# Residual add for the last slot tiles moved from GpSimd to the Vector engine, with the norm steps between Vector instructions rearranged

A Trainium2 kernel in raw Bass, reviewed for correctness before it was run.

## The reference

~~~python
import numpy as np
import jax
import jax.numpy as jnp
def _softmax(x, axis=-1):
    return jax.nn.softmax(x, axis=axis)
def _gelu(x):
    return jax.nn.gelu(x, approximate=True)
def _silu(x):
    return jax.nn.silu(x)
def _sigmoid(x):
    return jax.nn.sigmoid(x)
def _layernorm(x, axis=-1, eps=1e-05):
    m = jnp.mean(x, axis=axis, keepdims=True)
    v = jnp.var(x, axis=axis, keepdims=True)
    return (x - m) / jnp.sqrt(v + eps)
def _scatter_add(tgt, idx, src, axis=0):
    return tgt.at[idx].add(src)
def _segment_sum(src, seg, n):
    return jax.ops.segment_sum(src, seg, n)
kernel_name = 'mk_sandwich_d1_jaxref_r8_3201db'
def setup_inputs(seed: int=0):
    np.random.seed(seed)
    _w = jnp.asarray
    def _L0_attn_setup():
        import jax, jax.numpy as jnp
        import numpy as np
        NUM_HEADS = 16
        EMBED_DIM = 128
        def _linear_attention(x, Wq, bq, Wk, bk, Wv, bv, Wo, bo):
            B, S, D = x.shape
            H = NUM_HEADS
            hd = D // H
            v = (x @ Wv + bv).reshape(B, S, H, hd)
            q = (x @ Wq + bq).reshape(B, S, H, hd)
            k = (x @ Wk + bk).reshape(B, S, H, hd)
            q = jax.nn.elu(q) + 1.0
            k = jax.nn.elu(k) + 1.0
            qT = q.transpose(1, 0, 2, 3)
            kT = k.transpose(1, 0, 2, 3)
            vT = v.transpose(1, 0, 2, 3)
            s0 = jnp.zeros((B, H, hd, hd), dtype=x.dtype)
            z0 = jnp.zeros((B, H, hd), dtype=x.dtype)
            def step(carry, qkv):
                s, z = carry
                q_i, k_i, v_i = qkv
                s = s + jnp.einsum('bhd,bhm->bhdm', k_i, v_i)
                z = z + k_i
                qs = jnp.einsum('bhd,bhdm->bhm', q_i, s)
                qz = jnp.einsum('bhd,bhd->bh', q_i, z)[..., None]
                return ((s, z), qs / (qz + 1e-06))
            (_, _), values = jax.lax.scan(step, (s0, z0), (qT, kT, vT))
            values = values.transpose(1, 0, 2, 3).reshape(B, S, D)
            return values @ Wo + bo
        key = jax.random.key(seed)
        ks = jax.random.split(key, 6)
        B, S, D = (4, 256, EMBED_DIM)
        sc = 1.0 / np.sqrt(D)
        return {'x': jax.random.normal(ks[0], (B, S, D), dtype=jnp.float32), 'mask': jnp.ones((B, S), dtype=jnp.int32), 'Wq': jax.random.normal(ks[1], (D, D), dtype=jnp.float32) * sc, 'bq': jnp.zeros((D,), dtype=jnp.float32), 'Wk': jax.random.normal(ks[2], (D, D), dtype=jnp.float32) * sc, 'bk': jnp.zeros((D,), dtype=jnp.float32), 'Wv': jax.random.normal(ks[3], (D, D), dtype=jnp.float32) * sc, 'bv': jnp.zeros((D,), dtype=jnp.float32), 'Wo': jax.random.normal(ks[4], (D, D), dtype=jnp.float32) * sc, 'bo': jnp.zeros((D,), dtype=jnp.float32)}
    _L0_attn_in = _L0_attn_setup()
    def _L0_ffn_setup():
        import jax, jax.numpy as jnp
        import numpy as np
        E = 16
        H = 128
        F = 256
        TOP_K = 1
        B, S = (2, 128)
        key = jax.random.key(seed)
        ks = jax.random.split(key, 7)
        s = 0.02
        return {'hidden_states': jax.random.normal(ks[0], (B, S, H), jnp.float32), 'w_router': jax.random.normal(ks[1], (E, H), jnp.float32) * s, 'gate_up_proj': jax.random.normal(ks[2], (E, H, 2 * F), jnp.float32) * s, 'down_proj': jax.random.normal(ks[3], (E, F, H), jnp.float32) * s, 'w_gate': jax.random.normal(ks[4], (F, H), jnp.float32) * s, 'w_up': jax.random.normal(ks[5], (F, H), jnp.float32) * s, 'w_down': jax.random.normal(ks[6], (H, F), jnp.float32) * s}
    _L0_ffn_in = _L0_ffn_setup()
    _d = {'L0_attn_x': _L0_attn_in['x'], 'L0_attn_mask': _L0_attn_in['mask'], 'L0_attn_Wq': _L0_attn_in['Wq'], 'L0_attn_bq': _L0_attn_in['bq'], 'L0_attn_Wk': _L0_attn_in['Wk'], 'L0_attn_bk': _L0_attn_in['bk'], 'L0_attn_Wv': _L0_attn_in['Wv'], 'L0_attn_bv': _L0_attn_in['bv'], 'L0_attn_Wo': _L0_attn_in['Wo'], 'L0_attn_bo': _L0_attn_in['bo'], 'L0_ffn_w_router': _L0_ffn_in['w_router'], 'L0_ffn_gate_up_proj': _L0_ffn_in['gate_up_proj'], 'L0_ffn_down_proj': _L0_ffn_in['down_proj'], 'L0_ffn_w_gate': _L0_ffn_in['w_gate'], 'L0_ffn_w_up': _L0_ffn_in['w_up'], 'L0_ffn_w_down': _L0_ffn_in['w_down']}
    _x0 = _d['L0_attn_x']
    _d['L0_attn_x'] = jax.random.normal(jax.random.fold_in(jax.random.key(seed), 1), (16, 256, 128), dtype=_x0.dtype)
    del _x0
    return _d
def reference(L0_attn_x, L0_attn_mask, L0_attn_Wq, L0_attn_bq, L0_attn_Wk, L0_attn_bk, L0_attn_Wv, L0_attn_bv, L0_attn_Wo, L0_attn_bo, L0_ffn_w_router, L0_ffn_gate_up_proj, L0_ffn_down_proj, L0_ffn_w_gate, L0_ffn_w_up, L0_ffn_w_down):
    def _L0_attn_ref(x, mask, Wq, bq, Wk, bk, Wv, bv, Wo, bo):
        import jax, jax.numpy as jnp
        import numpy as np
        NUM_HEADS = 16
        EMBED_DIM = 128
        def _linear_attention(x, Wq, bq, Wk, bk, Wv, bv, Wo, bo):
            B, S, D = x.shape
            H = NUM_HEADS
            hd = D // H
            v = (x @ Wv + bv).reshape(B, S, H, hd)
            q = (x @ Wq + bq).reshape(B, S, H, hd)
            k = (x @ Wk + bk).reshape(B, S, H, hd)
            q = jax.nn.elu(q) + 1.0
            k = jax.nn.elu(k) + 1.0
            qT = q.transpose(1, 0, 2, 3)
            kT = k.transpose(1, 0, 2, 3)
            vT = v.transpose(1, 0, 2, 3)
            s0 = jnp.zeros((B, H, hd, hd), dtype=x.dtype)
            z0 = jnp.zeros((B, H, hd), dtype=x.dtype)
            def step(carry, qkv):
                s, z = carry
                q_i, k_i, v_i = qkv
                s = s + jnp.einsum('bhd,bhm->bhdm', k_i, v_i)
                z = z + k_i
                qs = jnp.einsum('bhd,bhdm->bhm', q_i, s)
                qz = jnp.einsum('bhd,bhd->bh', q_i, z)[..., None]
                return ((s, z), qs / (qz + 1e-06))
            (_, _), values = jax.lax.scan(step, (s0, z0), (qT, kT, vT))
            values = values.transpose(1, 0, 2, 3).reshape(B, S, D)
            return values @ Wo + bo
        return _linear_attention(x, Wq, bq, Wk, bk, Wv, bv, Wo, bo)
    def _L0_ffn_ref(hidden_states, w_router, gate_up_proj, down_proj, w_gate, w_up, w_down):
        import jax, jax.numpy as jnp
        import numpy as np
        E = 16
        H = 128
        F = 256
        TOP_K = 1
        B, S = (2, 128)
        b, s, h = hidden_states.shape
        x = hidden_states.reshape(-1, h)
        logits = x @ w_router.T
        _, top_idx = jax.lax.top_k(logits, TOP_K)
        mask = jax.nn.one_hot(top_idx, E, dtype=logits.dtype).sum(axis=1)
        scores = jax.nn.sigmoid(logits) * mask
        masked_inputs = scores.T[:, :, None] * x[None, :, :]
        gate_up = jnp.einsum('eth,ehf->etf', masked_inputs, gate_up_proj)
        gate, up = jnp.split(gate_up, 2, axis=-1)
        expert_out = jnp.einsum('etf,efh->eth', up * jax.nn.silu(gate), down_proj)
        shared = jax.nn.silu(x @ w_gate.T) * (x @ w_up.T) @ w_down.T
        out = shared + expert_out.sum(axis=0)
        return out.reshape(b, s, h)
    x = L0_attn_x
    x = x + _layernorm(_L0_attn_ref(_layernorm(x, axis=-1), L0_attn_mask, L0_attn_Wq, L0_attn_bq, L0_attn_Wk, L0_attn_bk, L0_attn_Wv, L0_attn_bv, L0_attn_Wo, L0_attn_bo), axis=-1)
    x = x + _layernorm(_L0_ffn_ref(_layernorm(x, axis=-1), L0_ffn_w_router, L0_ffn_gate_up_proj, L0_ffn_down_proj, L0_ffn_w_gate, L0_ffn_w_up, L0_ffn_w_down), axis=-1)
    return x
_drawn_inputs = setup_inputs
def setup_inputs(seed=0):
    import zlib
    import numpy as np
    out = dict(_drawn_inputs(seed))
    spreads = {'L0_attn_bq': (0.0, 0.4),
     'L0_attn_bk': (0.0, 0.464),
     'L0_attn_bv': (0.0, 0.1),
     'L0_attn_bo': (0.0, 0.1)}
    factors = {}
    for name, (base, spread) in spreads.items():
        noise = np.random.default_rng([zlib.crc32(name.encode()), seed]).standard_normal(out[name].shape)
        drawn = base * np.exp(spread * noise) if base else spread * noise
        out[name] = jnp.asarray(drawn.astype(out[name].dtype))
    for name, factor in factors.items():
        out[name] = (out[name] * factor).astype(out[name].dtype)
    return out
~~~

## The kernel before

This version passed the check below.

Parts that the change does not touch are left out, as marked.

~~~python
from contextlib import ExitStack
import concourse.bass as bass
from concourse import mybir
F32 = mybir.dt.float32
BF16 = mybir.dt.bfloat16
I32 = mybir.dt.int32
U32 = mybir.dt.uint32
ALU = mybir.AluOpType
ACT = mybir.ActivationFunctionType
AX = mybir.AxisListType.X
P = 128
EPS = 1e-5
EPS_DEN = 1e-6
RSQRT_MAGIC = float(0x5F3759DF)
def live(index, count):
    return not isinstance(index, int) or 0 <= index < count
def at_least(eng, sem, count):
    if not isinstance(count, int) or count > 0:
        eng.wait_ge(sem, count)
def run_steps(eng, body, first, lo, hi, last, unroll):
    assert (hi - lo) % unroll == 0
    for s in range(first, lo):
# ... lines 23 to 40 left out
def tiles(first, count=1):
    return bass.ds(first, count) if not isinstance(first, int) else slice(first, first + count)
def flat(ap):
    return ap.rearrange("p a b -> p (a b)")
class Series:
# ... lines 46 to 52 left out
def rstd_steps(nc, series, st, width, scratch, rs, nm):
# ... lines 54 to 57 left out
    yield series.done(tensor(t, mean_even, mean_odd, ALU.subtract))
    yield series.done(tensor(ve, sq_even, sq_odd, ALU.add))
    yield series.done(tensor(mean2, mean_even, mean_odd, ALU.add))
    series.wait()
    yield series.done(scalar(ve, ve, 1.0 / width, EPS, ALU.mult, ALU.add))
    yield series.done(fused(out=t, in0=t, scalar=0.25, in1=t, op0=ALU.mult, op1=ALU.mult))
    series.wait()
    yield series.done(tensor(ve, ve, t, ALU.add))
    series.wait()
    yield series.done(scalar(t.bitcast(I32), ve.bitcast(I32), 1, None, ALU.logical_shift_right))
    series.wait()
    yield series.done(scalar(y.bitcast(I32), t.bitcast(I32), -1.0, RSQRT_MAGIC, ALU.mult, ALU.add))
    for k in range(3):
        series.wait()
# ... lines 72 to 74 left out
        series.wait()
        yield series.done(fused(out=rs if k == 2 else y, in0=t, scalar=1.5, in1=y, op0=ALU.add, op1=ALU.mult))
    series.wait()
    yield fused(out=nm, in0=mean2, scalar=-0.5, in1=rs, op0=ALU.mult, op1=ALU.mult)
RSTD_STEPS = 17
ALLOC_STEPS = 18
# ... lines 81 to 84 left out
def build(nc, x, wq, wk, wv, wo, bq, bk, bv, bo, w_router_t, gate_up, down, w_gate_t, w_up_t, w_down_t, out):
    B, S, D = x.shape
    NH = 16
    HD = D // NH
    E = w_router_t.shape[1]
    F = w_gate_t.shape[1]
    FC = F // P
    NTOK = B * S
    NT = NTOK // P
    TPB = S // P
    ST = (NTOK + E * (P - 1)) // P
    GT = 4
    NG = NT // GT
    QUADS = -(-ST // 4)
    GD = GT * D
    KVW = NH * HD * HD
    assert D == P and TPB == 2 and NT % GT == 0
    RW = 2 * D + 4
    SCALE, SHIFT, TOKEN = 2 * D, 2 * D + 1, 2 * D + 2
    x_dram = x.rearrange("b s d -> (b s) d").rearrange("(t p) d -> p t d", p=P)
    out_rows = out.rearrange("b s d -> (b s) d")
    sorted_rows = nc.dram_tensor("sorted_rows", (ST * P, RW), F32, kind="Internal").ap()
    sorted_tiles = sorted_rows.rearrange("(j p) d -> p j d", p=P)
    cleared_rows = sorted_rows.rearrange("(p j) d -> p j d", p=P)
    with ExitStack() as ctx:
        def sb(name, shape, dt=F32):
            return ctx.enter_context(nc.sbuf_tensor(name, shape, dt))
        def sem(name):
            return ctx.enter_context(nc.semaphore(name))
# ... lines 114 to 134 left out
        bias_rows = sb("bias_rows", [P, 4 * D], BF16)
        rows = sb("rows", [P, ST, RW])
        stats = sb("stats", [P, NT, 6])
        rs1 = sb("rs1", [P, NT])
# ... lines 139 to 197 left out
        nmean3 = sb("nmean3", [P, 4])
        yn = sb("yn", [P, 4, D])
        token_i = sb("token_i", [P, ST], I32)
        bank = [ctx.enter_context(nc.psum_tensor(f"bank{i}", [P, 512], F32)) for i in range(8)]
        CHUNKS = [(0, 4), (4, 12), (12, NT)]
# ... lines 203 to 217 left out
        s_elu = sem("elu_halves_ready")
        s_v = sem("v_ready")
        s_qk = sem("qk_ready")
        s_kv = sem("kv_ready")
        s_z = sem("z_summed")
        s_s = sem("state_summed")
        s_chain = sem("attention_steps")
        s_att = sem("att_ready")
        s_att_t = sem("att_transposed")
        s_attT = sem("attT_ready")
        s_y = sem("y_projected")
        s_y_out = sem("y_stored")
        s_series2 = sem("norm_steps2")
        s_norm2 = sem("norms2_ready")
        s_x1 = sem("residual_added")
        s_ya = sem("attention_normed")
        s_xm = sem("xm_ready")
        s_xm_t = sem("xm_transposed")
        s_xmT = sem("xmT_ready")
        s_gu = sem("shared_gate_up")
        s_silu = sem("shared_silu")
        s_h = sem("shared_h")
        s_sh = sem("shared_down")
        s_sh_out = sem("shared_stored")
        s_logit = sem("logits_ready")
        s_top = sem("top_found")
        s_route = sem("routing_steps")
        s_chosen = sem("expert_chosen")
        s_rank = sem("ranks_counted")
        s_alloc = sem("allocation_steps")
        s_slot = sem("slots_ready")
        s_tanh = sem("half_tanh_ready")
        s_score = sem("score_ready")
        s_scale = sem("scales_ready")
        s_scattered = sem("rows_scattered")
        s_tile_rank = sem("tile_ranks_ready")
        s_tile_row = sem("tile_ranks_turned")
        s_experts = sem("tile_experts_ready")
        s_quad = [sem(f"quad_loaded{i}") for i in range(4)]
        s_loaded = sem("slot_quads_loaded")
        s_xs = sem("xs_ready")
        s_xs_t = sem("xs_transposed")
        s_xsT = sem("xsT_ready")
        s_wn = sem("expert_weights_copied")
        s_gue = sem("expert_gate_up")
        s_silue = sem("expert_silu")
        s_he = sem("expert_h_ready")
        s_de = sem("expert_down")
        s_sum = sem("ffn_summed")
        s_stats3 = sem("ffn_stats_ready")
        s_series3 = sem("norm_steps3")
        s_yn = sem("ffn_normed")
        s_fin = sem("output_ready")
        s_out = sem("output_stored")
        CH = 6
        SN = RSTD_STEPS + 1
        SQ = RSTD_STEPS + 1
        ps_qkv = [bank[0], bank[1]]
        ps_s = [(bank[2], bank[3]), (bank[4], bank[5])]
        ps_xT, ps_o = bank[6], bank[7]
        ps_t2, ps_r, ps_y2, ps_rank = bank[6], bank[0], bank[1], bank[7]
        ps_g, ps_u = [bank[2], bank[3]], [bank[4], bank[5]]
        ps_gue, ps_ye, ps_xs = [bank[2], bank[3]], [bank[0], bank[1]], bank[6]
        ps_turn = bank[5]
        block = ctx.enter_context(nc.Block())
        @block.sync
        def _(sp):
            for c, (t0, t1) in enumerate(CHUNKS):
                sp.dma_start(rows[:, t0:t1, 0:D], x_dram[:, t0:t1, :]).then_inc(s_x[c], 16)
                if c == 0:
                    for n, w in enumerate((wq, wk, wv)):
                        sp.dma_start(w_qkv[:, n * D:(n + 1) * D], w).then_inc(s_w, 16)
                    sp.dma_start(w_o[:], wo).then_inc(s_w, 16)
            sp.dma_start(w_r[:], w_router_t).then_inc(s_w2, 16)
            sp.dma_start(w_g[:], w_gate_t).then_inc(s_w2, 16)
            sp.dma_start(w_u[:], w_up_t).then_inc(s_w2, 16)
            sp.dma_start(w_d[:], w_down_t.rearrange("(c f) h -> f c h", f=P)).then_inc(s_w2, 16)
            sp.wait_ge(s_zero, 1)
            for j in range(0, ST, ST - NT):
                n = min(ST - NT, ST - j)
                sp.dma_start(cleared_rows[:, j:j + n, :], rows[:, NT:NT + n, :]).then_inc(s_cleared, 16)
            for e in range(0, E, 4):
                sp.dma_start(w_exp[:, e:e + 4, :],
                             gate_up[e:e + 4].rearrange("e h f -> h e f")).then_inc(s_wexp, 16)
                for c in range(FC):
                    sp.dma_start(w_exp_down[:, e:e + 4, c, :],
                                 down[e:e + 4, c * P:(c + 1) * P].rearrange("e f h -> f e h")).then_inc(s_wexp, 16)
            sp.wait_ge(s_scattered, 16 * NT)
            quads = [(q, min(q + 4, ST)) for q in range(0, ST, 4)]
            for n, (j0, j1) in enumerate(quads):
                if n >= 4:
                    sp.wait_ge(s_quad[n % 4], 16 * (n // 4))
                    sp.sem_inc(s_loaded, 1)
                sp.dma_start(rows[:, j0:j1, :], sorted_tiles[:, j0:j1, :]).then_inc(s_quad[n % 4], 16)
            for n in range(len(quads), len(quads) + 4):
                sp.wait_ge(s_quad[n % 4], 16 * (n // 4))
                sp.sem_inc(s_loaded, 1)
        @block.gpsimd
        def _(pool):
            for n, b in enumerate((bq, bk, bv, bo)):
                pool.dma_start(bias[:, n * D:(n + 1) * D],
                               b.rearrange("(o d) -> o d", o=1).to_broadcast([P, D])).then_inc(s_bias, 16)
            whole = dict(allow_small_or_imprecise_dtypes=True)
            nc.gpsimd.iota(col_index[:], [[1, P]], 0, 0, **whole).then_inc(s_iota, 1)
            nc.gpsimd.iota(row_index[:], [[0, 1]], 0, 1, **whole).then_inc(s_iota, 1)
            nc.gpsimd.iota(row_start[:], [[0, 1]], 0, P, **whole).then_inc(s_iota, 1)
            nc.gpsimd.memset(rows[:, NT:ST, :], 0.0).then_inc(s_zero, 1)
            nc.gpsimd.iota(rows[:, 0:NT, TOKEN], [[-P, NT]], NTOK, -1, **whole)
            nc.gpsimd.memset(rows[:, 0:NT, TOKEN + 1], 0.0)
            def step1(t, u):
                pool.wait_ge(s_qk, t + 1)
                pool.wait_ge(s_v, t + 1)
                at_least(pool, s_s, t - 2)
                k = qk[:, u, D:2 * D].rearrange("p (h o d) -> p h o d", h=NH, o=1).to_broadcast([P, NH, HD, HD])
                v = vv[:, u % 2, :].rearrange("p (h m o) -> p h m o", h=NH, o=1).to_broadcast([P, NH, HD, HD])
                nc.gpsimd.tensor_tensor(kv[:, u, :].rearrange("p (h m d) -> p h m d", h=NH, m=HD),
                                        k, v, ALU.mult).then_inc(s_kv, 1)
            run_steps(pool, step1, 0, 4, NT, NT, 4)
            for g in range(NG):
                u = g % 2
                own = slice(GT * g, GT * (g + 1))
                pool.wait_ge(s_tanh, g + 1)
                nc.gpsimd.tensor_scalar(score[:, u, :], half_tanh[:], 0.5, 0.5,
                                        ALU.mult, ALU.add).then_inc(s_score, 1)
                pool.wait_ge(s_score, g + 1)
                pos = slice(GT * (g + 1), GT * (g + 2))
                nc.gpsimd.tensor_tensor(rows[:, own, SCALE], rstd2[:, 0, pos], score[:, u, :],
                                        ALU.mult).then_inc(s_scale, 1)
                nc.gpsimd.tensor_tensor(rows[:, own, SHIFT], nmean2[:, 0, pos], score[:, u, :],
                                        ALU.mult).then_inc(s_scale, 1)
                pool.wait_ge(s_scale, 2 * g + 2)
                pool.wait_ge(s_sh_out, g + 1)
                pool.wait_ge(s_slot, g + 1)
                if g == 0:
                    pool.wait_ge(s_cleared, 16 * len(range(0, ST, ST - NT)))
                for t in range(GT * g, GT * (g + 1)):
                    nc.gpsimd.indirect_dma_start(
                        out=sorted_rows, out_offset=bass.IndirectOffsetOnAxis(ap=slot_i[:, t:t + 1], axis=0),
                        in_=rows[:, t, :], in_offset=None).then_inc(s_scattered, 16)
            for j in range(ST + 1):
                if j < ST:
                    r = flat(rows[:, j:j + 1, 0:D])
                    pool.wait_ge(s_yn, j + 1)
                    nc.gpsimd.tensor_tensor(r, r, yn[:, j % 4, :], ALU.add).then_inc(s_fin, 1)
                if j > 0:
                    pool.wait_ge(s_fin, j)
                    nc.gpsimd.indirect_dma_start(
                        out=out_rows, out_offset=bass.IndirectOffsetOnAxis(ap=token_i[:, j - 1:j], axis=0),
                        in_=rows[:, j - 1, 0:D], in_offset=None,
                        bounds_check=NTOK - 1, oob_is_err=False).then_inc(s_out, 16)
            pool.wait_ge(s_out, 16 * ST)
        @block.scalar
        def _(act):
            def step1(t, u):
                if live(t + 4, NT):
                    at = t + 4
                    act.wait_ge(s_norm1, len(CHUNKS) if not isinstance(t, int) else
                                1 + max(c for c, (t0, _) in enumerate(CHUNKS) if t0 <= at))
                    at_least(act, s_xn_t, t + 3)
                    nc.scalar.activation(xn[:, u % 2, :], flat(rows[:, tiles(at), 0:D]), ACT.Identity,
                                         bias=nm1[:, tiles(at)], scale=rs1[:, tiles(at)]).then_inc(s_xn, 1)
                if live(t + 3, NT):
                    act.wait_ge(s_xn_t, t + 4)
                    at_least(act, s_qkv, t + 2)
                    nc.scalar.copy(xnT[:, (u + 3) % 2, :], ps_xT[:, 0:D]).then_inc(s_xnT, 1)
                if live(t - 1, NT):
                    act.wait_ge(s_att_t, t)
                    at_least(act, s_y, t - 1)
                    nc.scalar.copy(attT[:], ps_o[:, 0:D]).then_inc(s_attT, 1)
                if live(t + 2, NT):
                    act.wait_ge(s_qkv, t + 3)
                    at_least(act, s_qk, t + 1)
                    nc.scalar.activation(ex[:, u % 2, :], ps_qkv[u % 2][:, 0:2 * D], ACT.Exp).then_inc(s_elu, 1)
                    nc.scalar.activation(rl[:, u % 2, :], ps_qkv[u % 2][:, 0:2 * D], ACT.Relu).then_inc(s_elu, 1)
                    at_least(act, s_kv, t + 1)
                    nc.scalar.copy(vv[:, u % 2, :], ps_qkv[u % 2][:, 2 * D:3 * D]).then_inc(s_v, 1)
                if live(t - 1, NT):
                    act.wait_ge(s_y, t)
                    nc.scalar.copy(flat(rows[:, tiles(t - 1), D:2 * D]), ps_o[:, D:2 * D]).then_inc(s_y_out, 1)
            def step2(s, u):
                if live(s, NG):
                    for f in range(FC):
                        act.wait_ge(s_gu, 2 * s + 1 + f)
                        at_least(act, s_h, 2 * s - 1 + f)
                        nc.scalar.activation(silu_g[:, f, :], ps_g[f][:], ACT.Silu).then_inc(s_silu, 1)
                if live(s + 1, NG):
                    act.wait_ge(s_xm_t, s + 2)
                    at_least(act, s_logit, s)
                    nc.scalar.copy(xmT[:, (u + 1) % 2, :], ps_t2[:]).then_inc(s_xmT, 1)
                if live(s + 3, NG):
                    act.wait_ge(s_norm2, s + 4)
                    for k in range(GT):
                        c = tiles(GT * (s + 3) + k)
                        ins = nc.scalar.activation(
                            ya[:, (u + 1) % 2, k * D:(k + 1) * D], flat(rows[:, c, D:2 * D]),
                            ACT.Identity, bias=nmean2[:, 1, c], scale=rstd2[:, 1, c])
                    ins.then_inc(s_ya, 1)
                if live(s + 2, NG):
                    act.wait_ge(s_norm2, s + 4)
                    at_least(act, s_xm_t, s + 1)
                    for k in range(GT):
                        c = tiles(GT * (s + 3) + k)
                        ins = nc.scalar.activation(
                            xm[:, u % 2, k * D:(k + 1) * D], flat(rows[:, tiles(GT * (s + 2) + k), 0:D]),
                            ACT.Identity, bias=nmean2[:, 0, c], scale=rstd2[:, 0, c])
                    ins.then_inc(s_xm, 1)
                if live(s, NG):
# ... lines 425 to 427 left out
                    act.wait_ge(s_sh, s + 1)
                    nc.scalar.copy(rows[:, tiles(GT * s, GT), D:2 * D],
                                   ps_y2[:].rearrange("p (t d) -> p t d", d=D)).then_inc(s_sh_out, 1)
            run_steps(act, step1, -4, 4, 28, NT - 1, 4)
# ... lines 432 to 438 left out
            def step3(q, u):
                j = 4 * q + u
                if live(j + 4, ST):
                    e = act.value_load(tile_expert[0:1, tiles(j + 4)], min_val=0, max_val=E - 1)
                    if u == 0:
                        act.wait_ge(s_loaded, q + 2)
                    at_least(act, s_xs_t, j + 3)
                    r = rows[:, tiles(j + 4), :]
                    nc.scalar.activation(xs[:, u % 2, :], flat(r[:, :, 0:D]), ACT.Identity,
                                         bias=flat(r[:, :, SHIFT:SHIFT + 1]),
                                         scale=flat(r[:, :, SCALE:SCALE + 1])).then_inc(s_xs, 1)
                if live(j + 3, ST):
                    act.wait_ge(s_xs_t, j + 4)
                    at_least(act, s_gue, j + 2)
                    nc.scalar.copy(xsT[:, (u + 1) % 2, :], ps_xs[:, 0:D]).then_inc(s_xsT, 1)
                if live(j + 2, ST):
                    act.wait_ge(s_gue, j + 3)
                    at_least(act, s_he, j + 1)
                    nc.scalar.activation(silu_e[:, u % 2, :], ps_gue[u % 2][:, 0:F], ACT.Silu).then_inc(s_silue, 1)
                if live(j + 4, ST):
                    nc.scalar.copy(w_now[:, u % 2, :], flat(w_exp[:, bass.ds(e, 1), :])).then_inc(s_wn, 1)
            run_quads(act, step3, -1, 1, 9, 12)
        @block.vector
        def _(dve):
# ... lines 463 to 465 left out
            def norm_chunk(c):
# ... lines 467 to 469 left out
                for t in range(t0, t1):
                    ins = nc.vector.bn_stats(stats[:, t, :], rows[:, t, 0:D])
                setup.done(ins)
                return rstd_steps(nc, setup, [stats[:, r, n] for n in range(6)], D,
# ... lines 474 to 485 left out
            nc.vector.tensor_scalar(from_last[:], col_index[:, 0:E], -1.0, float(E),
                                    ALU.mult, ALU.add).then_inc(s_const, 1)
            nc.vector.memset(taken[:, 1, :], 0.0)
            nc.vector.memset(room[:, 1, :], 0.0)
# ... lines 490 to 492 left out
            for n in range(3):
                src = bias if n == 0 else bias_left
                setup.done(nc.vector.tensor_copy(bias_part[:, n, :], src[:]))
                setup.wait()
# ... lines 497 to 501 left out
            def step1(t, u):
# ... lines 503 to 507 left out
                if live(t + 1, NT):
                    dve.wait_ge(s_elu, 2 * (t + 2))
                    n = (u + 1) % 4
                    nc.vector.scalar_tensor_tensor(out=qk[:, n, :], in0=ex[:, n % 2, :], scalar=1.0,
                                                   in1=rl[:, n % 2, :], op0=ALU.min, op1=ALU.add).then_inc(s_qk, 1)
                if live(t, NT):
                    dve.wait_ge(s_chain, CH * t + 1)
                    nc.vector.tensor_reduce(den[:], zq[:].rearrange("p (h d) -> p h d", h=NH), AX,
                                            ALU.add).then_inc(s_chain, 1)
                    dve.wait_ge(s_s, t + 1)
                    for half in range(2):
# ... lines 519 to 525 left out
                    dve.wait_ge(s_chain, CH * t + 2)
                    nc.vector.tensor_scalar(rden[:], den[:], EPS_DEN, None, ALU.add).then_inc(s_chain, 1)
                    dve.wait_ge(s_chain, CH * t + 3)
                    nc.vector.tensor_reduce(num[:], prod[:].rearrange("p (n d) -> p n d", d=HD), AX,
                                            ALU.add).then_inc(s_chain, 1)
                    dve.wait_ge(s_chain, CH * t + 4)
                    nc.vector.reciprocal(rden[:], rden[:]).then_inc(s_chain, 1)
# ... lines 533 to 538 left out
            def slot_steps(g, u):
# ... lines 540 to 546 left out
                totals = ps_rank[:, GT * E:(GT + 1) * E]
                yield sr.done(tensor(taken[:, now, :], taken[:, last, :], totals, ALU.add))
                yield sr.done(tensor(room_left[:], room[:, last, :], taken[:, last, :], ALU.subtract))
                yield sr.done(tensor(shift_taken[:], shift[:, last, :], taken[:, last, :], ALU.add))
                sr.wait()
                yield sr.done(fused(out=need[:], in0=taken[:, now, :], scalar=float(P - 1), in1=room[:, last, :],
                                    op0=ALU.add, op1=ALU.subtract))
                yield sr.done(tensor(in_new[:], ranks, wide(room_left[:]), ALU.is_ge))
                yield sr.done(tensor(slot_of[:], ranks, wide(shift_taken[:]), ALU.add))
                sr.wait()
                yield sr.done(scalar(need[:], need[:], 7, 7, ALU.logical_shift_right, ALU.logical_shift_left))
                sr.wait()
                yield sr.done(nc.vector.tensor_copy(grown[:], need[:]))
                sr.wait()
                yield sr.done(nc.vector.tensor_tensor_scan(given[:], ones[:, 0:E], grown[:], 0.0, ALU.mult, ALU.add))
                yield sr.done(tensor(room[:, now, :], room[:, last, :], grown[:], ALU.add))
                sr.wait()
                yield sr.done(scalar(ends[:, now, :], given[:], ends[:, last, E - 1:E], None, ALU.add))
                sr.wait()
                yield sr.done(tensor(shift_new[:], ends[:, now, :], room[:, now, :], ALU.subtract))
                yield nc.vector.tensor_copy(flat(all_ends[:, tiles(g), :]), ends[:, now, :])
                sr.wait()
                yield sr.done(tensor(shift_gain[:], shift_new[:], shift[:, last, :], ALU.subtract))
# ... lines 570 to 573 left out
                sr.wait()
                yield sr.done(tensor(slot_of[:], slot_of[:], in_new[:], ALU.add))
                yield tensor(shift[:, now, :], shift[:, last, :], moved[:], ALU.add)
                sr.wait()
                yield sr.done(tensor(slot_of[:], slot_of[:], chosen[:, now, :, :], ALU.mult))
                sr.wait()
                yield sr.done(nc.vector.tensor_reduce(slot[:], slot_of[:], AX, ALU.add))
                sr.wait()
                yield nc.vector.tensor_copy(slot_i[:, tiles(GT * g, GT)], slot[:]).then_inc(s_slot, 1)
# ... lines 583 to 607 left out
            def step2(s, u):
                alloc = slot_steps(s - 1, 1 - u) if live(s - 1, NG) else iter(())
                mains = h_and_choice_steps(s, u) if live(s, NG) else iter(())
                norm = Series(dve, s_series2, SN * (s + 3))
                if isinstance(s, int) and s < 0:
                    dve.wait_ge(s_y_out, NT if s == -1 else GT * (s + 4))
                for k in range(GT):
                    if live(s + 3, NG):
                        ins = nc.vector.bn_stats(stats2[:, 1, k, :], flat(rows[:, tiles(GT * (s + 3) + k), D:2 * D]))
                    if k > 1:
                        next(alloc, None)
                if live(s + 2, NG):
                    dve.wait_ge(s_ya, s + 3)
                    xg = rows[:, tiles(GT * (s + 2), GT), 0:D]
                    nc.vector.tensor_tensor(xg, xg, ya[:, u % 2, :].rearrange("p (t d) -> p t d", d=D),
                                            ALU.add).then_inc(s_x1, 1)
                    next(alloc, None)
                    dve.wait_ge(s_x1, s + 3)
                    nc.vector.memset(wait_taker[:], 0.0)
                    for k in range(GT):
                        ins = nc.vector.bn_stats(stats2[:, 0, k, :], flat(rows[:, tiles(GT * (s + 2) + k), 0:D]))
                        if k < GT - 1:
                            next(alloc, None), next(alloc, None)
                kinds = slice(0 if live(s + 2, NG) else 1, 2 if live(s + 3, NG) else 1)
                if kinds.start < kinds.stop:
                    norm.done(ins)
# ... lines 634 to 637 left out
                    for i, ins in enumerate(norms):
                        last = ins
                        next(alloc, None)
                        if i > 3 and i % 2 == 0:
                            next(mains, None)
                    last.then_inc(s_norm2, 1)
                for _ in alloc:
                    next(mains, None)
                for _ in mains:
                    pass
            step1(-1, 3)
            for c in range(1, len(CHUNKS)):
                finish(norm_chunk(c)).then_inc(s_norm1, 1)
                step1(c - 1, c - 1)
            run_steps(dve, step1, len(CHUNKS) - 1, 4, 28, NT - 2, 4)
            step2(-3, 1)
            step1(NT - 2, 2)
            step2(-2, 0)
            step1(NT - 1, 3)
            run_steps(dve, step2, -1, 1, 5, NG + 1, 2)
            dve.wait_ge(s_slot, NG)
            dve.wait_ge(s_iota, 3)
            setup.done(nc.vector.tensor_scalar(flat(passed[:]), flat(all_ends[:]), row_start[:], None, ALU.is_le))
            setup.wait()
            nc.vector.tensor_reduce(tile_rank[:], flat(passed[:]), AX, ALU.add).then_inc(s_tile_rank, 1)
            dve.wait_ge(s_tile_row, 1)
            setup.done(nc.vector.tensor_copy(tile_expert[:], ps_turn[0:1, 0:P]))
            setup.wait()
            nc.vector.tensor_scalar(tile_expert[:], tile_expert[:], E - 1, None, ALU.bitwise_and).then_inc(s_experts, 1)
            norms3 = {}
            def step3(q, u):
                j = 4 * q + u
                def norm_step(count=1):
                    for _ in range(count):
                        next(norms3["steps"], None)
                if u == 0 and live(q - 1, QUADS):
                    n = min(4, ST - 4 * (q - 1)) if isinstance(q, int) else 4
                    norm = Series(dve, s_series3, SQ * (q - 1))
                    norms3["n"] = n
                    norms3["steps"] = norm_quad(q, n, norm)
                elif u == 0:
                    norms3["steps"] = iter(())
                if live(j - 8, ST):
                    i = tiles(j - 8)
                    if u == 0:
                        dve.wait_ge(s_series3, SQ * (q - 1))
                    if live(j - 12, ST):
                        dve.wait_ge(s_fin, j - 11)
                    nc.vector.tensor_scalar(yn[:, u, :], flat(rows[:, i, D:2 * D]), rstd3[:, u:u + 1],
                                            nmean3[:, u:u + 1], ALU.mult, ALU.add).then_inc(s_yn, 1)
                if u:
                    norm_step()
                at_least(dve, s_sum, min(j, ST) if isinstance(j, int) else j)
                if live(j + 2, ST):
                    dve.wait_ge(s_silue, j + 3)
                    at_least(dve, s_de, j + 1)
                    nc.vector.tensor_tensor(hT_e[:, u % 2, :], silu_e[:, u % 2, :], ps_gue[u % 2][:, F:2 * F],
                                            ALU.mult).then_inc(s_he, 1)
                if live(j - 1, ST):
                    nc.vector.bn_stats(stats3[:, (u + 3) % 4, :],
                                       flat(rows[:, tiles(j - 1), D:2 * D])).then_inc(s_stats3, 1)
                norm_step()
                norm_step()
                if live(j, ST):
                    r = flat(rows[:, tiles(j), D:2 * D])
                    dve.wait_ge(s_de, j + 1)
                    nc.vector.tensor_tensor(r, ps_ye[u % 2][:, 0:D], r, ALU.add).then_inc(s_sum, 1)
                norm_step()
                if u == 3:
                    norm_step(20)
            def norm_quad(q, n, norm):
                dve.wait_ge(s_stats3, min(4 * q, ST) if isinstance(q, int) else 4 * q)
                for ins in rstd_steps(nc, norm, [stats3[:, 0:n, k] for k in range(6)], D,
                                      [scratch3[:, k, 0:n] for k in range(4)], rstd3[:, 0:n], nmean3[:, 0:n]):
                    last = ins
                    yield ins
                norm.done(last)
                c = tiles(4 * (q - 1), n)
                yield nc.vector.tensor_scalar(token_i[:, c], rows[:, c, TOKEN], -1.0, float(NTOK),
                                              ALU.mult, ALU.add)
            run_quads(dve, step3, -1, 3, 11, QUADS + 2)
        @block.tensor
        def _(pe):
            def step1(t, u):
                odd = u % 2 == 1
                if live(t + 3, NT):
                    pe.wait_ge(s_xn, t + 4)
                    at_least(pe, s_xnT, t + 3)
                    nc.tensor.transpose(ps_xT[:, 0:D], xn[:, (u + 3) % 2, :], ident[:]).then_inc(s_xn_t, 1)
                if live(t, NT):
                    pe.wait_ge(s_qk, t + 1)
                    pe.wait_ge(s_v, t + 1)
                    z = ps_qkv[u % 2][:, 3 * D:4 * D]
                    if odd:
                        nc.tensor.matmul(z, ones[:], qk[:, u - 1, D:2 * D], start=True, stop=False)
                    nc.tensor.matmul(z, upto[:], qk[:, u, D:2 * D], start=not odd, stop=True).then_inc(s_z, 1)
                    pe.wait_ge(s_kv, t + 1)
                    at_least(pe, s_chain, CH * (t - 2) + 3)
                    for half in range(2):
                        cols = slice(half * 512, (half + 1) * 512)
                        if odd:
                            nc.tensor.matmul(ps_s[1][half][:], ones[:], kv[:, u - 1, cols], start=True, stop=False)
                        ins = nc.tensor.matmul(ps_s[u % 2][half][:], upto[:], kv[:, u, cols],
                                               start=not odd, stop=True)
                    ins.then_inc(s_s, 1)
                if live(t - 1, NT):
                    pe.wait_ge(s_att, t)
                    at_least(pe, s_y_out, t - 1)
                    nc.tensor.transpose(ps_o[:, 0:D], att[:, (u + 1) % 2, :], ident[:]).then_inc(s_att_t, 1)
                if live(t + 2, NT):
                    pe.wait_ge(s_xnT, t + 3)
                    if isinstance(t, int) and t == -2:
                        pe.wait_ge(s_const, 10)
                        pe.wait_ge(s_w, 64)
                    at_least(pe, s_chain, CH * t + 1)
                    nc.tensor.matmul(ps_qkv[u % 2][:, 0:3 * D], ones_bf[:], bias_rows[:, 0:3 * D],
                                     start=True, stop=False)
                    nc.tensor.matmul(ps_qkv[u % 2][:, 0:3 * D], xnT[:, u % 2, :], w_qkv[:],
                                     start=False, stop=True).then_inc(s_qkv, 1)
                if live(t - 1, NT):
                    pe.wait_ge(s_attT, t)
                    nc.tensor.matmul(ps_o[:, D:2 * D], ones_bf[:], bias_rows[:, 3 * D:4 * D],
                                     start=True, stop=False)
                    nc.tensor.matmul(ps_o[:, D:2 * D], attT[:], w_o[:], start=False, stop=True).then_inc(s_y, 1)
            pe.wait_ge(s_const, 1)
# ... lines 763 to 815 left out
            def step3(q, u):
                j = 4 * q + u
                if live(j, ST):
                    e = pe.value_load(tile_expert[0:1, tiles(j)], min_val=0, max_val=E - 1)
                if live(j + 3, ST):
                    pe.wait_ge(s_xs, j + 4)
                    at_least(pe, s_xsT, j + 3)
                    nc.tensor.transpose(ps_xs[:, 0:D], xs[:, (u + 1) % 2, :], ident[:]).then_inc(s_xs_t, 1)
                if live(j + 2, ST):
                    pe.wait_ge(s_xsT, j + 3)
                    pe.wait_ge(s_wn, j + 3)
# ... lines 827 to 831 left out
                    ins.then_inc(s_gue, 1)
                if live(j, ST):
                    pe.wait_ge(s_he, j + 1)
                    at_least(pe, s_sum, j - 1)
                    for c in range(FC):
                        ins = nc.tensor.matmul(ps_ye[u % 2][:, 0:D], hT_e[:, u % 2, c * P:(c + 1) * P],
                                               flat(w_exp_down[:, bass.ds(e, 1), c, :]),
                                               start=c == 0, stop=c == FC - 1)
                    ins.then_inc(s_de, 1)
            pe.wait_ge(s_experts, 1)
            pe.wait_ge(s_wexp, 16 * (E // 4) * (1 + FC))
            run_quads(pe, step3, -1, 1, 9, QUADS)
_INS = ["x", "wq", "wk", "wv", "wo", "bq", "bk", "bv", "bo", "w_router_t", "gate_up", "down",
        "w_gate_t", "w_up_t", "w_down_t"]
def kernel(**inputs):
# ... lines 847 to 860 left out
    for name in _INS:
        a = np.ascontiguousarray(laid[name])
        arrays[f"in_{name}"] = a
        args.append(nc.dram_tensor(f"in_{name}", a.shape, mybir.dt.from_np(a.dtype), kind="ExternalInput").ap())
    out = nc.dram_tensor("out_0", laid["x"].shape, F32, kind="ExternalOutput").ap()
# ... lines 866 to 869 left out
~~~

## The change

In the tail of the expert phase, GpSimd both adds the normed FFN result to each residual tile and issues the indirect store of the tile before. The change leaves it the adds for all but the last two quads of slot tiles and gives the remaining adds to the Vector engine, which has little expert work left by then. The Vector engine adds right after it writes `yn` and signals the same `s_fin`, so the store loop still counts finished tiles. The norm steps are redistributed through each Vector step to fill gaps between its main instructions.

~~~diff
--- before.py
+++ after.py
@@ -271,8 +271,9 @@
         s_out = sem("output_stored")
         CH = 6
         SN = RSTD_STEPS + 1
         SQ = RSTD_STEPS + 1
+        ADDED_BY_POOL = 4 * (QUADS - 2)
         ps_qkv = [bank[0], bank[1]]
         ps_s = [(bank[2], bank[3]), (bank[4], bank[5])]
         ps_xT, ps_o = bank[6], bank[7]
         ps_t2, ps_r, ps_y2, ps_rank = bank[6], bank[0], bank[1], bank[7]
@@ -354,9 +355,9 @@
                     nc.gpsimd.indirect_dma_start(
                         out=sorted_rows, out_offset=bass.IndirectOffsetOnAxis(ap=slot_i[:, t:t + 1], axis=0),
                         in_=rows[:, t, :], in_offset=None).then_inc(s_scattered, 16)
             for j in range(ST + 1):
-                if j < ST:
+                if j < ADDED_BY_POOL:
                     r = flat(rows[:, j:j + 1, 0:D])
                     pool.wait_ge(s_yn, j + 1)
                     nc.gpsimd.tensor_tensor(r, r, yn[:, j % 4, :], ALU.add).then_inc(s_fin, 1)
                 if j > 0:
@@ -692,18 +693,23 @@
                     dve.wait_ge(s_silue, j + 3)
                     at_least(dve, s_de, j + 1)
                     nc.vector.tensor_tensor(hT_e[:, u % 2, :], silu_e[:, u % 2, :], ps_gue[u % 2][:, F:2 * F],
                                             ALU.mult).then_inc(s_he, 1)
+                if u:
+                    norm_step()
                 if live(j - 1, ST):
                     nc.vector.bn_stats(stats3[:, (u + 3) % 4, :],
                                        flat(rows[:, tiles(j - 1), D:2 * D])).then_inc(s_stats3, 1)
                 norm_step()
-                norm_step()
+                if live(j - 8, ST) and isinstance(j, int) and j - 8 >= ADDED_BY_POOL:
+                    dve.wait_ge(s_yn, j - 7)
+                    nc.vector.tensor_tensor(flat(rows[:, i, 0:D]), flat(rows[:, i, 0:D]), yn[:, u, :],
+                                            ALU.add).then_inc(s_fin, 1)
                 if live(j, ST):
                     r = flat(rows[:, tiles(j), D:2 * D])
                     dve.wait_ge(s_de, j + 1)
                     nc.vector.tensor_tensor(r, ps_ye[u % 2][:, 0:D], r, ALU.add).then_inc(s_sum, 1)
-                norm_step()
+                norm_step(2 if u < 3 else 1)
                 if u == 3:
                     norm_step(20)
             def norm_quad(q, n, norm):
                 dve.wait_ge(s_stats3, min(4 * q, ST) if isinstance(q, int) else 4 * q)
~~~

## The check

The check is the build for the chip, then a run in the instruction-level simulator with its race detector on. The run must end, and the outputs must be finite and agree with the reference within bounds. The ways it can end:

A. it passes
B. a data race: two accesses to the same memory (SBUF, PSUM or DRAM) that nothing orders, a PSUM bank conflict among them
C. a semaphore race: a wait that different increments can meet, or an increment or clear that is not ordered with a wait and can change what the wait sees
D. deadlock or hang: instructions wait on each other for ever, whether the build finds the cycle, the simulator stops, or the run times out
E. NaN or inf turns up in an output or on the way
F. wrong values: finite, but they differ from the reference by more than the check allows
G. a read of memory that was never written or still holds another tile's data, or an access out of bounds
H. the build refuses the kernel: no space, an operand or instruction that the hardware rules do not allow, or a check of the builder such as low-precision accumulation
I. the chip stops the program with an error

## The review, before the run

**Sizes.** NTOK = 4096, NT = 32, ST = 6128 // 128 = 47, QUADS = 12, so `ADDED_BY_POOL` = 40. GpSimd adds slots 0–39 and the Vector engine adds 40–46.

**Coverage: safe.** Slot 40 is handled at j = 48, q = 12. `run_quads(dve, step3, -1, 3, 11, QUADS + 2)` loops over q = 3..10, so q = 11..13 are unrolled with integer j. The `isinstance(j, int)` guard therefore drops no slot. `s_fin` ends at 40 + 7 = 47, and the last store waits for 47.

**Norm steps: safe.**
- The first step of a quad still follows the `bn_stats` at u = 0, so the wait on `s_stats3` can be met.
- Three steps run at u = 0 as before, so the statistics are read before u = 1 overwrites `stats3[:, 0]`.
- By the end of u = 2, 3 + 5 + 5 = 13 steps have run (11 before). `rs` is written near step 17, after the u = 3 read of `rstd3`.
- `Series` counts are unchanged, and the remainder is flushed by `norm_step(20)`.

**New add: operands safe.** `i` is `slice(j-8, j-7)`, so both views are [P, D] in SBUF on the same partitions. `dve.wait_ge(s_yn, j - 7)` covers the `yn` just written. The residual half of `rows` is disjoint from the D:2D half.

**`token_i` for slots 40+: safe.** It is written by the Vector engine a quad earlier. GpSimd now sees it through the Vector engine's `s_fin` instead of `s_yn`.

**`s_fin`: least trust.** It used to have one incrementer, GpSimd, in slot order. A value of n then meant slots 0..n-1 were added. Now GpSimd and the Vector engine both increment it, and intermediate values are waited on.

The Vector engine's first increment comes at j = 48. The only wait on GpSimd before it is `dve.wait_ge(s_fin, j - 11)`, which is 37. That proves slots 0–36 only; the adds of slots 37, 38 and 39 may still be pending. The other waits at that step are on the Vector engine's own counters or the expert pipeline. The Vector engine can then write `yn[:, 0]`, add slot 40 and raise `s_fin`.

Two kinds of wait become ambiguous:

1. **Reuse of `yn`.** At j = 49 the Vector engine waits for 38 before overwriting `yn[:, 1]`, which GpSimd reads for slot 37. The value 38 can be slots 0–37, or slots 0–36 plus slot 40. In the second case the wait is met by the Vector engine's own increment, and `yn[:, 1]` is overwritten under GpSimd's read. The waits for 39 and 40 at j = 50 and 51 have the same hole for `yn[:, 2]` and `yn[:, 3]`.

2. **Stores.** `pool.wait_ge(s_fin, j)` at j = 38, 39 and 40 guards the stores of slots 37, 38 and 39. At j = 40, 39 GpSimd increments plus one from the Vector engine give 40 while the add of slot 39 may be unfinished. GpSimd program order does not replace the wait. The GPSIMD Engine Reference in the Trainium skill says completion gates whatever waits on the semaphore and does not hold back the next Pool instruction.

From 41 up, the store waits need at least one Vector increment, and those arrive in order, so the stored row itself is finished. The harm to the data is confined to 38–40.

GpSimd may in practice finish slot 39 before the Vector engine reaches slot 40, since a norm flush lies between. No line makes that so. Other partial waits in this kernel avoid such mixing: quad loads use four `s_quad` semaphores, and `s_loaded` is raised only by SP. A separate semaphore for the Vector adds, or a wait for `s_fin >= 40` before the first of them, would close the hole.

**Deadlock and build: unlikely.** GpSimd's first 40 adds need only `s_yn`, and the new instruction is an ordinary `tensor_tensor`.

**Numerics: unchanged.** It is the same fp32 add on another engine.

Chances: A 13%, B 9%, C 72%, D 2%, E 0.5%, F 1.5%, G 0.5%, H 1%, I 0.5%.

Forecast: C

## The result

The version failed with a semaphore race.

~~~text
SemaphoreRace: DVE (I-4216) increments semaphore 172:output_ready from 40 to 41 and is not ordered after Pool (I-570)'s wait for it >= 38, which can be met by Pool (I-561) (incremented it to 38) and also by this update: on hardware the wait may pass after either.
~~~

## The repair

A later version passed the same check. Against the failing version:

~~~diff
--- before.py
+++ after.py
@@ -262,18 +262,19 @@
         s_gue = sem("expert_gate_up")
         s_silue = sem("expert_silu")
         s_he = sem("expert_h_ready")
         s_de = sem("expert_down")
         s_sum = sem("ffn_summed")
         s_stats3 = sem("ffn_stats_ready")
         s_series3 = sem("norm_steps3")
         s_yn = sem("ffn_normed")
         s_fin = sem("output_ready")
+        s_fin_last = sem("last_outputs_ready")
         s_out = sem("output_stored")
         CH = 6
         SN = RSTD_STEPS + 1
         SQ = RSTD_STEPS + 1
         ADDED_BY_POOL = 4 * (QUADS - 2)
         ps_qkv = [bank[0], bank[1]]
         ps_s = [(bank[2], bank[3]), (bank[4], bank[5])]
         ps_xT, ps_o = bank[6], bank[7]
         ps_t2, ps_r, ps_y2, ps_rank = bank[6], bank[0], bank[1], bank[7]
@@ -355,19 +356,22 @@
                     nc.gpsimd.indirect_dma_start(
                         out=sorted_rows, out_offset=bass.IndirectOffsetOnAxis(ap=slot_i[:, t:t + 1], axis=0),
                         in_=rows[:, t, :], in_offset=None).then_inc(s_scattered, 16)
             for j in range(ST + 1):
                 if j < ADDED_BY_POOL:
                     r = flat(rows[:, j:j + 1, 0:D])
                     pool.wait_ge(s_yn, j + 1)
                     nc.gpsimd.tensor_tensor(r, r, yn[:, j % 4, :], ALU.add).then_inc(s_fin, 1)
                 if j > 0:
-                    pool.wait_ge(s_fin, j)
+                    if j <= ADDED_BY_POOL:
+                        pool.wait_ge(s_fin, j)
+                    else:
+                        pool.wait_ge(s_fin_last, j - ADDED_BY_POOL)
                     nc.gpsimd.indirect_dma_start(
                         out=out_rows, out_offset=bass.IndirectOffsetOnAxis(ap=token_i[:, j - 1:j], axis=0),
                         in_=rows[:, j - 1, 0:D], in_offset=None,
                         bounds_check=NTOK - 1, oob_is_err=False).then_inc(s_out, 16)
             pool.wait_ge(s_out, 16 * ST)
         @block.scalar
         def _(act):
             def step1(t, u):
                 if live(t + 4, NT):
@@ -677,19 +681,19 @@
                     norms3["n"] = n
                     norms3["steps"] = norm_quad(q, n, norm)
                 elif u == 0:
                     norms3["steps"] = iter(())
                 if live(j - 8, ST):
                     i = tiles(j - 8)
                     if u == 0:
                         dve.wait_ge(s_series3, SQ * (q - 1))
                     if live(j - 12, ST):
-                        dve.wait_ge(s_fin, j - 11)
+                        dve.wait_ge(s_fin, min(j - 11, ADDED_BY_POOL) if isinstance(j, int) else j - 11)
                     nc.vector.tensor_scalar(yn[:, u, :], flat(rows[:, i, D:2 * D]), rstd3[:, u:u + 1],
                                             nmean3[:, u:u + 1], ALU.mult, ALU.add).then_inc(s_yn, 1)
                 if u:
                     norm_step()
                 at_least(dve, s_sum, min(j, ST) if isinstance(j, int) else j)
                 if live(j + 2, ST):
                     dve.wait_ge(s_silue, j + 3)
                     at_least(dve, s_de, j + 1)
                     nc.vector.tensor_tensor(hT_e[:, u % 2, :], silu_e[:, u % 2, :], ps_gue[u % 2][:, F:2 * F],
@@ -697,19 +701,19 @@
                 if u:
                     norm_step()
                 if live(j - 1, ST):
                     nc.vector.bn_stats(stats3[:, (u + 3) % 4, :],
                                        flat(rows[:, tiles(j - 1), D:2 * D])).then_inc(s_stats3, 1)
                 norm_step()
                 if live(j - 8, ST) and isinstance(j, int) and j - 8 >= ADDED_BY_POOL:
                     dve.wait_ge(s_yn, j - 7)
                     nc.vector.tensor_tensor(flat(rows[:, i, 0:D]), flat(rows[:, i, 0:D]), yn[:, u, :],
-                                            ALU.add).then_inc(s_fin, 1)
+                                            ALU.add).then_inc(s_fin_last, 1)
                 if live(j, ST):
                     r = flat(rows[:, tiles(j), D:2 * D])
                     dve.wait_ge(s_de, j + 1)
                     nc.vector.tensor_tensor(r, ps_ye[u % 2][:, 0:D], r, ALU.add).then_inc(s_sum, 1)
                 norm_step(2 if u < 3 else 1)
                 if u == 3:
                     norm_step(20)
             def norm_quad(q, n, norm):
                 dve.wait_ge(s_stats3, min(4 * q, ST) if isinstance(q, int) else 4 * q)
~~~

## Which parts matter

Each of these was run through the same check:

- only the part of the repair at lines 271 to 271 (from `s_out = sem("output_stored")`) of the failing version: failed with a semaphore race, as before
- only the part of the repair at lines 686 to 686 (from `dve.wait_ge(s_fin, j - 11)`) of the failing version: failed with a semaphore race, as before
- the repair without its part at lines 364 to 364 (from `pool.wait_ge(s_fin, j)`) of the failing version: deadlocked ("DeadlockException: Deadlock detected! / simulate(): machine quiescent with 5 timeline(s) still parked — deadlock: /   core 0 I-5662: parked on SemWait { wait: SyncWait { sync_type: semaphore, id: 97, ant_name: Some("barrier_Pool_Activation_PE_DVE_SP_release"), wait_mode: sem_ge_imm, wait_value: Some(1), wait_reg: None }, receive_overhead_ns: 4 }")
- the repair without its part at lines 686 to 686 (from `dve.wait_ge(s_fin, j - 11)`) of the failing version: deadlocked ("DeadlockException: Deadlock detected! / simulate(): machine quiescent with 6 timeline(s) still parked — deadlock: /   core 0 I-4266: parked on SemWait { wait: SyncWait { sync_type: semaphore, id: 172, ant_name: Some("output_ready"), wait_mode: sem_ge_imm, wait_value: Some(41), wait_reg: None }, receive_overhead_ns: 7 }")
- the repair without its part at lines 706 to 706 (from `ALU.add).then_inc(s_fin, 1)`) of the failing version: failed with a semaphore race, as before

## Why

**The fault.** After the change, `s_fin` (named `output_ready`) is raised by two engines. GpSimd raises it for slots 0–39, under `if j < ADDED_BY_POOL:`, and the Vector engine raises it for slots 40–46 with the new `ALU.add).then_inc(s_fin, 1)`. Intermediate values are still waited on in two places: `pool.wait_ge(s_fin, j)` before each store and `dve.wait_ge(s_fin, j - 11)` before `yn` is reused.

**How the message arises.** ST is 47 and QUADS is 12, so `ADDED_BY_POOL` is 40. The Vector engine adds slot 40 at j = 48. Its own last wait on `s_fin` before that is for 48 − 11 = 37, which proves only that slots 0–36 are added.

GpSimd raises in slot order, so its increment to 38 is the add of slot 37. The wait for 38 stands in its trip j = 38 and guards the store of slot 37. Nothing holds the Vector engine's first increment until after that wait. The wait can therefore be met by GpSimd's 38th increment, or by 37 GpSimd increments plus the Vector engine's one. The message says exactly this.

In the simulated run the order appears to have been harmless: the flagged update took the count from 40 to 41, so, if it is the Vector engine's first, all 40 GpSimd adds had finished. The checker objects to the order that was possible, not to one that occurred.

**The repair.** It adds `s_fin_last` and has the Vector engine raise it: `ALU.add).then_inc(s_fin_last, 1)`. `s_fin` again has one incrementer and ends at 40, so a value n again means slots 0..n−1. This removes the ambiguity and does not merely silence the check. Without that one part, the run fails with the race as before.

The other parts make the waits fit the split count:

- GpSimd's stores from slot 40 on wait for `pool.wait_ge(s_fin_last, j - ADDED_BY_POOL)`. Without this part the run deadlocks. In GpSimd's code all 40 increments of `s_fin` come before the trip j = 41, which would then wait for 41, and no later instruction raises it. The printed line shows only an instruction parked on the closing barrier; that GpSimd is the engine stuck at 41 comes from the code.
- The Vector engine's wait is capped: `min(j - 11, ADDED_BY_POOL)`. Without the cap it waits for 41 at j = 52, before its add of slot 44. GpSimd's last increment, to 40, is already behind it. The message shows the wait on `output_ready` with value 41. Capped, the waits from j = 52 ask for 40. The earlier reader of the same `yn` buffer is then the Vector engine's own add, which its wait on `s_series3` at j = 52 covers.

The cap alone and the semaphore declaration alone each still fail with the race.

The redistributed norm steps have nothing to do with the failure: the repaired version keeps them and passes. It also keeps the adds on the Vector engine; what it changes is the semaphore they raise and the waits that count them.

**Not settled.** Only one race is printed. Whether GpSimd's waits for 39 and above, or the Vector engine's own waits from 38 on, would also be reported is not shown. Keeping one semaphore and having the Vector engine wait for `s_fin >= 40` before its first add is not run.

## On a chip

It could do harm on a chip: if GpSimd's add of slot 37 is still running when the Vector engine finishes slot 40, at j = 49 `yn[:, 1]` may be overwritten while GpSimd reads it. This rests on the code and on the tool's words "on hardware the wait may pass after either". No run shows the bad order happening, and the count in the message suggests that the simulated run did not have it.

## The review in hindsight

The review was right, and the deciding step was to ask what the Vector engine's first increment is ordered after: "The only wait on GpSimd before it is `dve.wait_ge(s_fin, j - 11)`, which is 37." From that it listed waits that two increments can meet, and `pool.wait_ge(s_fin, j)` at 38, the one the tool named, is among them.

It led with the `yn` reuse waits, while the tool reported the store wait. Both come from the same shared counter, so this does not change the cause. It proposed "A separate semaphore for the Vector adds", which is what the repair does. It did not add that the waits above 40 must then move to the new semaphore or be capped; the partial runs show that leaving out either of these deadlocks.

## What to carry to other kernels

When work that signals a counting semaphore is split between two engines, look at every wait for an intermediate value. Compare the last value the new incrementer has itself waited for before its increment with the values that any engine, itself included, still waits for; a wait in that gap that no other ordering covers may be met by either engine, even if the simulated order is harmless. If a separate semaphore is the cure, recount every wait on the old one against its new final value: here a wait for 41 on a counter that stops at 40 accounts for the deadlocks of two partial repairs, one by the tool's message and one by the code.
